# A change to a kernel

A Trainium2 kernel in raw Bass. Each change is traced through the code before it is run; then its result is given, and at the end why.

## The inputs

From the reference program:

~~~python
kernel_name = 'mk_perceiver_d2_seqx_r8_900b1e'
~~~

The reference program's inputs, by name, type and shape:

~~~text
x: float32 [16, 32, 256]
ctx_2048: float32 [16, 512, 256]
mask_BxS2_ik0: int32 [16, 512]
L0_xattn_wq: float32 [256, 256]
L0_xattn_bq: float32 [256]
L0_xattn_wkv: float32 [512, 256]
L0_xattn_bkv: float32 [512]
L0_xattn_wp: float32 [256, 256]
L0_xattn_bp: float32 [256]
L0_attn_Wq: float32 [256, 2048]
L0_attn_Wk: float32 [256, 2048]
L0_attn_Wv: float32 [256, 2048]
L0_attn_Wo: float32 [2048, 256]
L0_attn_lambda_q1: float32 [64]
L0_attn_lambda_k1: float32 [64]
L0_attn_lambda_q2: float32 [64]
L0_attn_lambda_k2: float32 [64]
L0_attn_gn_weight: float32 [2048]
L0_attn_gn_bias: float32 [2048]
L0_ffn_w_gating: float32 [2, 256, 1024]
L0_ffn_w_linear: float32 [1024, 256]
L1_xattn_Wq: float32 [256, 256]
L1_xattn_bq: float32 [256]
L1_xattn_Wk: float32 [256, 256]
L1_xattn_bk: float32 [256]
L1_xattn_Wv: float32 [256, 256]
L1_xattn_bv: float32 [256]
L1_xattn_Wo: float32 [256, 256]
L1_xattn_bo: float32 [256]
L1_xattn_ln_gamma: float32 [256]
L1_xattn_ln_beta: float32 [256]
L1_xattn_residual_scale: float32 []
L1_attn_wq_down: float32 [256, 192]
L1_attn_q_norm_w: float32 [192]
L1_attn_wq_up: float32 [192, 2048]
L1_attn_wq_rope: float32 [192, 1024]
L1_attn_wkv_down: float32 [256, 64]
L1_attn_kv_norm_w: float32 [64]
L1_attn_wkv_up: float32 [64, 4096]
L1_attn_wk_rope: float32 [256, 64]
L1_attn_wo: float32 [2048, 256]
L1_ffn_w_fc: float32 [1024, 256]
L1_ffn_w_proj: float32 [256, 1024]
~~~

## The kernel

This version passes the check below. Parts that the changes do not touch are left out, as marked.

~~~python
import concourse.bass as bass
from concourse import mybir
from contextlib import ExitStack
F32 = mybir.dt.float32
BF16 = mybir.dt.bfloat16
FP8 = mybir.dt.float8e4
I32 = mybir.dt.int32
U32 = mybir.dt.uint32
U16 = mybir.dt.uint16
ALU = mybir.AluOpType
ACT = mybir.ActivationFunctionType
AX = mybir.AxisListType
P = 128
NB = 16
SQ = 32
D = 256
NC = D // P
ROWS = NB * SQ
# ... lines 19 to 25 left out
G = H // HG
# ... lines 27 to 33 left out
def wait(eng, sem, value):
    if isinstance(value, int) and value <= 0:
        return
    eng.wait_ge(sem, value)
class Chain:
    def __init__(self, eng, sem):
        self.eng, self.sem, self.n = eng, sem, 0
    def link(self, ins):
        self.n += 1
        ins.then_inc(self.sem, 1)
        self.eng.wait_ge(self.sem, self.n)
    def mark(self, ins):
        self.n += 1
        ins.then_inc(self.sem, 1)
    def join(self, but=0):
        self.eng.wait_ge(self.sem, self.n - but)
# ... lines 50 to 90 left out
def norm_stats(nc, v, e, f, k, rows=None):
    ts = f.groups[k]
    n, a = len(ts), f.stats + 2 * ts[0]
    for t in ts:
        nc.vector.bn_stats(e.stats[:, t, :], rows(t) if rows else e.X[:, t, :]).then_inc(e.s_stats, 1)
# ... lines 96 to 99 left out
    cols = slice(ts[0], ts[-1] + 1)
    nc.vector.tensor_scalar(e.ve[:, cols], e.mv[:, cols, 1], EPS, None, ALU.add).then_inc(e.s_var, 1)
def norm_power(nc, g, e, f, k):
    cols = slice(f.groups[k][0], f.groups[k][-1] + 1)
    g.wait_ge(e.s_var, f.at + k + 1)
    nc.gpsimd.tensor_tensor(e.rstd[:, cols], e.ve[:, cols], e.neghalf[:, cols], ALU.pow).then_inc(e.s_rstd, 1)
def norm_rows(nc, v, e, f, k, signal=None, rows=None):
    v.wait_ge(e.s_rstd, f.at + k + 1)
    for t in f.groups[k]:
        nc.vector.tensor_scalar(e.Y[:, t, :], rows(t) if rows else e.X[:, t, :], e.mv[:, t, 0:1], e.rstd[:, t:t + 1],
                                ALU.subtract, ALU.mult).then_inc(e.s_y if signal is None else signal, 1)
def keep_busy(nc, e, bank, n):
    for _ in range(n):
        nc.tensor.matmul(bank[:, 0:P], e.ident, e.ident, start=True, stop=True)
# ... lines 114 to 121 left out
def norm_cols(nc, act, e, f, k, bank, dst, scale=None, saturate=None):
# ... lines 123 to 128 left out
def finish(nc, v, e, residual, f, done):
    for k in range(2):
# ... lines 131 to 133 left out
        if k:
            v.sem_inc(done, 1)
# ... lines 136 to 149 left out
def xattn(nc, e, take, sem, L0, d):
    nm, me = ("x0", X0) if L0 else ("x1", X1)
    f = e.fronts[me]
    after = e.fronts[me + 1] if me + 1 < e.stages else None
# ... lines 154 to 209 left out
    B = e.B
    U, S, O = (B[0], B[1]), (B[2], B[3], B[4], B[5]), (B[6], B[7])
    TOKENS, CHANNELS = B[2], O[0][:, D:2 * D]
    TURNB, OUTB, YB = O[1], O[0], O[1] if L0 else O[0]
# ... lines 214 to 222 left out
    def load_early(sp, n):
        cols = lambda a: a.rearrange("(c p) n -> p c n", p=P)
        sp.dma_start(wkv[:, :, 0:D], cols(d.wkT)).then_inc(s_wk, 16)
        load_ctx(sp, 0)
        sp.dma_start(wkv[:, :, D:2 * D], cols(d.wvT)).then_inc(s_kv_in, 16)
# ... lines 228 to 230 left out
    def load_rest(sp):
        cols = lambda a: a.rearrange("(c p) n -> p c n", p=P)
# ... lines 233 to 251 left out
    def separate(g, b):
        mask = e.headmask[:, HG:HG + 2] if L0 else e.headmask[:, 0:HG]
        wait(g, s_scores, 4 * (b + 1 - QBUFS))
        for h in range(NC):
            cols = qT[:, h, b * SQ:(b + 1) * SQ]
# ... lines 257 to 261 left out
    def pool(g):
# ... lines 263 to 274 left out
        for t in range(NT):
            nc.gpsimd.tensor_tensor(e.X[:, t, :], e.X[:, t, :], bo if L0 else bet, ALU.add).then_inc(s_xb, 1)
# ... lines 277 to 299 left out
    def unit_pe(pe, u):
# ... lines 301 to 304 left out
        wait(pe, s_ev[i % 2], 2 * b + i // 2)
# ... lines 306 to 323 left out
    def scores_rows(pe, b):
# ... lines 325 to 327 left out
        wait(pe, s_pT_act, 2 * b)
        wait(pe, s_pT_dve, 2 * b)
# ... lines 330 to 338 left out
    def scores_cols(pe, b, kp):
# ... lines 340 to 343 left out
        wait(pe, s_mx, 4 * b + 2 * kp - 2)
# ... lines 345 to 358 left out
    def values(pe, b, g):
        if L0:
            pe.wait_ge((s_pT_act, s_pT_dve)[g % 2], 2 * b + g // 2 + 1)
        if g == 0:
# ... lines 363 to 368 left out
            wait(pe, s_o, b - 1)
# ... lines 370 to 384 left out
    def turn_taken(pe, t):
# ... lines 386 to 388 left out
        for g in range(G):
            cols = TURNB[:, g * P:(g + 1) * P]
            if L0:
                cols = TURNB.rearrange("p (h r w) -> p h r w", h=NC, r=G)[:, :, g, :]
            last = nc.tensor.transpose(cols, oc[:, g, :], e.ident)
        last.then_inc(s_turned, 1)
    def turn_out(pe, t):
# ... lines 396 to 402 left out
        for c in range(NC):
            cols = slice(c * P, (c + 1) * P)
# ... lines 405 to 563 left out
    def exp_rows(act, b, g):
        act.wait_ge(s_mx, 4 * b + g + 1)
        wait(act, s_pT, 4 * (b - 1) + g + 1)
        nc.scalar.activation(pr[g], S[g], ACT.Exp, bias=nmx[:, g:g + 1]).then_inc(s_exp, 1)
    def exp_cols(act, b, k):
        act.wait_ge(s_mx, 4 * b + k // 2 * 2 + 2)
        if k == 0:
            wait(act, s_pv, 4 * (b - 1))
        nc.scalar.activation(pTk[b % 2][k], clip[k // 2][:, k % 2, :], ACT.Exp, bias=mb[:, b, k:k + 1],
                             scale=m01[:, b, k:k + 1]).then_inc(s_exp, 1)
    def copy_pT_act(act, b, g):
        act.wait_ge(s_pT, 4 * b + g + 1)
        wait(act, s_pv, 4 * (b - 1) + g + 1)
        nc.scalar.activation(pT[g].rearrange("p k q -> p (k q)"), S[g], ACT.Copy).then_inc(s_pT_act, 1)
    def take_out(act, b):
        act.wait_ge(s_pv, 4 * b + 4)
        u = b % BPT
        if u == 0:
            wait(act, s_turned, b // BPT)
        nc.scalar.activation(oc[:, :, u * SQ:(u + 1) * SQ], O[b % 2][:, 0:G * SQ].rearrange("p (g q) -> p g q", g=G),
                             ACT.Copy).then_inc(s_o, 1)
    def copy_out_cols(act, t):
# ... lines 586 to 588 left out
        wait(act, s_rows, t)
# ... lines 590 to 624 left out
    def act(act):
# ... lines 626 to 640 left out
        else:
            act.wait_ge(s_qT, 1)
            act.wait_ge(s_small, 1)
            nc.scalar.activation(qT[:, 0, :], B[4], ACT.Identity, bias=bs[:, 0:1], scale=DH ** -0.5).then_inc(s_qT_out, 1)
# ... lines 645 to 667 left out
    def maximum(v, b, g):
        v.wait_ge(s_scores, 4 * b + g + 1)
        nc.vector.tensor_reduce(nmx[:, g:g + 1], S[g], AX.X, ALU.max, negate=True).then_inc(s_mx, 1)
    def copy_pT_dve(v, b, g):
        v.wait_ge(s_pT, 4 * b + g + 1)
        wait(v, s_pv, 4 * (b - 1) + g + 1)
        nc.vector.tensor_copy(pT[g].rearrange("p k q -> p (k q)"), S[g]).then_inc(s_pT_dve, 1)
    def clip_cols(v, b, i):
        kp, r = i // 2, i % 2
        v.wait_ge(s_scores, 4 * b + i + 1)
        wait(v, s_exp, 4 * b + 2 * kp - 2)
# ... lines 679 to 681 left out
    def rows_ready(v, t):
# ... lines 683 to 689 left out
        else:
# ... lines 691 to 694 left out
            nc.vector.scalar_tensor_tensor(out=rc[:, 3, :], in0=rc[:, 2, :], scalar=1e-8, in1=o[:, :, DH],
                                           op0=ALU.add, op1=ALU.mult).then_inc(s_rc, 1)
# ... lines 697 to 703 left out
    def rows_whole(v, t):
# ... lines 705 to 707 left out
        if L0:
            e.ch.link(nc.vector.tensor_tensor(orow[:, t, :], orow[:, t, :], bv, ALU.add))
            whole_rows(nc, e.ch, orow[:, t:t + 1, :], 1, qx, whole[:, t:t + 1, :])
            v.sem_inc(s_or, 1)
        else:
            nc.vector.tensor_tensor(orow[:, t, :], orow[:, t, :], bv, ALU.add).then_inc(s_or, 1)
    def residual(v, t):
# ... lines 715 to 717 left out
        if L0:
# ... lines 719 to 721 left out
            nc.vector.tensor_tensor(e.X[:, t, :], orow[:, t, :], e.X[:, t, :], ALU.add).then_inc(s_res, 1)
        else:
            nc.vector.tensor_tensor(delta, OUTB[:, D:2 * D], bo, ALU.add).then_inc(s_res, 1)
    def delta_stats(v, t):
# ... lines 726 to 730 left out
        nc.vector.tensor_scalar(dve_, dmv[:, 1:2], rs2, EPS, ALU.mult, ALU.add).then_inc(s_dvar, 1)
    def delta_add(v, t):
# ... lines 733 to 736 left out
        e.ch.link(nc.vector.tensor_scalar(delta, delta, dmv[:, 0:1], drs, ALU.subtract, ALU.mult))
        e.ch.link(nc.vector.tensor_tensor(delta, delta, gam, ALU.mult))
        v.wait_ge(s_xb, t + 1)
        e.ch.link(nc.vector.tensor_tensor(e.X[:, t, :], e.X[:, t, :], delta, ALU.add))
# ... lines 741 to 784 left out
    def before_dve(v):
        v.wait_ge(s_w, 16 * n_weights)
        if not L0:
            e.ch.mark(nc.vector.tensor_scalar(m01, maski, 0.5, None, ALU.is_gt))
            e.ch.link(nc.vector.tensor_scalar(rs, rs, 0.0, 0.3, ALU.max, ALU.min))
            e.ch.mark(nc.vector.tensor_scalar(mb, m01, 50.0, -50.0, ALU.mult, ALU.add))
            e.ch.mark(nc.vector.tensor_tensor(rs2, rs, rs, ALU.mult))
            e.ch.join()
# ... lines 793 to 796 left out
    def dve(v, done):
        if L0:
# ... lines 799 to 804 left out
            e.ch.mark(nc.vector.tensor_copy(identb, e.ident))
            whole_rows(nc, e.ch, wq, NC, qq, wq8)
            v.sem_inc(s_wq, 1)
            e.ch.mark(nc.vector.tensor_scalar(swq, qq.s[:, 0:NC], DH ** -0.5, None, ALU.mult))
# ... lines 809 to 812 left out
            v.sem_inc(e.s_y, NT)
            v.wait_ge(s_wT, 1)
            nc.vector.tensor_copy(wqT.rearrange("p c n -> p (c n)"), B[2]).then_inc(s_wT_out, 1)
            whole_rows(nc, e.ch, wp, NC, qp, wp8)
            v.sem_inc(s_wq, 1)
            v.wait_ge(s_qT, 1)
            e.ch.link(nc.vector.tensor_copy(pr[0], TOKENS))
            for c in range(NC):
                v.wait_ge(s_qT, c + 1)
                nc.vector.scalar_tensor_tensor(out=qT[:, c, :], in0=B[4 + c], scalar=swq[:, c:c + 1], in1=pr[0],
                                               op0=ALU.mult, op1=ALU.mult).then_inc(s_small, 1)
            v.wait_ge(s_wT, 2)
            nc.vector.tensor_copy(wpT.rearrange("p c n -> p (c n)"), B[3]).then_inc(s_wT_out, 1)
            v.wait_ge(s_wT, 3)
            nc.vector.tensor_copy(swp, CHANNELS).then_inc(s_wT_out, 1)
        else:
            before_dve(v)
            v.wait_ge(s_qT, 2)
            nc.vector.tensor_scalar(qT[:, 1, :], B[5], bq[:, 1:2], DH ** -0.5, ALU.add, ALU.mult).then_inc(s_qT_out, 1)
# ... lines 832 to 836 left out
        last = NT - 1
# ... lines 838 to 850 left out
        v.sem_inc(done, 1)
# ... lines 852 to 861 left out
def attn(nc, e, take, sem, d):
    s_w = sem("a0_weights")
    f, after = e.fronts[A0], e.fronts[F0] if F0 < e.stages else None
# ... lines 865 to 872 left out
    wq, wk = ([take([P, NC, 2 * DV]) for _ in range(2)] for _ in range(2))
    gw, gb = take([P, H]), take([P, H])
    qT, kT = ([take([P, ROWS]) for _ in range(2)] for _ in range(2))
    va = [take([P, NT, 2 * DV]) for _ in range(2)]
    sc, ex = ([take([P, 2, NT, SQ]) for _ in range(2)] for _ in range(2))
    pr, mx, sm = take([P, NT, SQ]), take([P, 2, NT]), take([P, 2, NT])
    pT = [take([P, NT, 2 * SQ]) for _ in range(2)]
    gst, gve, grs = take([P, 2, 6]), take([P, NT]), [take([P, NT]) for _ in range(2)]
    nrm, oT = ([take([P, NT, DV]) for _ in range(2)] for _ in range(2))
    lv, lp, ls, le, nlam = take([P, 4, DA]), take([P, 2, DA]), take([P, 2]), take([P, 2]), take([P, 1])
    wmean = take([P, NC, 2])
    B = e.B
    PROJ, TB, ACC = (B[0], B[1]), B[5], (B[6], B[7])
    SC = e.psum[:, 2:4, 0:NT * SQ].rearrange("p c (t k) -> p c t k", t=NT)
    OB = e.psum[:, 2:4, P:3 * P]
    N_W = 7
    gw_scale = 1.0 - LAMBDA_INIT
    def load_early(sp):
        sp.dma_start(wv, d.L0_attn_Wv.rearrange("(c p) n -> p c n", p=P)).then_inc(s_wv, 16)
        for i, l in enumerate((d.L0_attn_lambda_q1, d.L0_attn_lambda_q2, d.L0_attn_lambda_k1, d.L0_attn_lambda_k2)):
# ... lines 893 to 903 left out
    def centre_dve(v, p):
# ... lines 905 to 907 left out
        nc.vector.tensor_reduce(wmean, w, AX.X, ALU.add).then_inc(s_centre, 1)
# ... lines 909 to 911 left out
        for c in range(NC):
            ins = nc.vector.tensor_tensor(w[:, c], w[:, c], wmean[:, c, :].unsqueeze(2).to_broadcast([P, 2, DV]), ALU.subtract)
            if c == NC - 1:
                ins.then_inc(s_centre, 1)
    def small_dve(v):
        v.wait_ge(s_small_in, 16 * 6)
        e.ch.link(nc.vector.tensor_tensor(lp, lv[:, 0:2, :], lv[:, 2:4, :], ALU.mult))
        nc.vector.tensor_reduce(ls, lp, AX.X, ALU.add).then_inc(s_lam, 1)
        e.ch.mark(nc.vector.tensor_scalar(gw, gw, gw_scale, None, ALU.mult))
        e.ch.link(nc.vector.tensor_scalar(gb, gb, gw_scale, None, ALU.mult))
        v.sem_inc(s_lam, 1)
# ... lines 923 to 937 left out
    def home(g):
        return (B[0], B[1], B[4], B[5])[g] if g < EARLY else PROJ[g % 2]
    def project_part(pe, g, cols):
        w, f = (wq, wk)[g % 2][0], slice(g // 2 * DV, (g // 2 + 1) * DV)
        for c in range(NC):
            last = nc.tensor.matmul(home(g)[:, cols], w[:, c, f], e.yT[:, c, cols], start=(c == 0), stop=(c == NC - 1))
        return last
    def project_early(pe, *numbers):
        pe.wait_ge(s_w_in[0], 32)
        for g in range(*numbers):
            project_part(pe, g, slice(0, HEAD))
    def project(pe, g):
# ... lines 950 to 952 left out
        wait(pe, s_qkv, g - 1 if g >= EARLY + 2 else g - EARLY + 1)
        bank = PROJ[g % 2]
        if j < 4:
            if j == 0:
                pe.wait_ge(s_w_in[p % 2], 32 * (p // 2 + 1))
            w, f = (wq, wk)[j % 2][p % 2], slice(j // 2 * DV, (j // 2 + 1) * DV)
# ... lines 959 to 968 left out
    def scores(pe, h):
        u = h % 2
        pe.wait_ge(s_qkv, 6 * (h // 2) + 2 * u + 2)
        wait(pe, s_sub, h)
        wait(pe, s_var, h - 1)
        for t in range(NT):
            for c in range(2):
                a = slice(DA * c, DA * c + DA)
                for k in range(BPT):
                    r = slice(t * P + k * SQ, t * P + (k + 1) * SQ)
                    last = nc.tensor.matmul(B[2 + c][k * SQ:(k + 1) * SQ, t * SQ:(t + 1) * SQ], qT[u][a, r], kT[u][a, r],
                                            start=True, stop=True)
        last.then_inc(s_scores, 1)
    def values(pe, h):
# ... lines 983 to 985 left out
        wait(pe, s_norm, h)
        pe.wait_ge(s_sub, min(h + 2, H))
        for t in range(NT):
            for r in range(2):
                a, q = slice(64 * r, 64 * r + 64), slice(t % 2 * 64, t % 2 * 64 + 64)
# ... lines 991 to 993 left out
    def turn(pe, h):
        pe.wait_ge(s_norm, h + 1)
        wait(pe, s_oT, h)
# ... lines 997 to 999 left out
    def out_rows(pe, h):
        pe.wait_ge(s_oT, h + 1)
        for t in range(NT):
            ins = nc.tensor.matmul(ACC[t // 2][:, (t % 2) * D:(t % 2 + 1) * D], oT[h % 2][:, t, :], wo[:, h, :],
# ... lines 1004 to 1009 left out
    def pe(pe):
        pe.wait_ge(e.s_yT_out, f.all)
        for g in range(EARLY):
            project_part(pe, g, slice(HEAD, ROWS)).then_inc(s_proj, 1)
# ... lines 1014 to 1040 left out
    def copy_projected(act, g):
# ... lines 1042 to 1045 left out
        if j < 4:
            wait(act, s_scores, 2 * p + j // 2 - 1)
            dst = (qT, kT)[j % 2][j // 2]
        else:
            wait(act, s_pv, 2 * p - 2)
            dst = va[p % 2][:, 2 * j - 8:2 * j - 6, :].rearrange("p t f -> p (t f)")
        nc.scalar.activation(dst, home(g), ACT.Copy).then_inc(s_qkv, 1)
    def copy_oT(act, h):
        act.wait_ge(s_turn, h + 1)
        wait(act, s_rows, 2 * (h - 1))
        nc.scalar.activation(oT[h % 2].rearrange("p t (r x) -> p r t x", r=2),
                             TB.rearrange("p (r t x) -> p r t x", r=2, t=NT), ACT.Identity,
                             bias=gb[:, h:h + 1], scale=gw[:, h:h + 1]).then_inc(s_oT, 1)
    def act(act):
# ... lines 1060 to 1062 left out
        for h in range(H):
            g = 3 * h + 2
            act.wait_ge(s_sub, h + 1)
            nc.scalar.activation(ex[h % 2], sc[h % 2], ACT.Exp, scale=DA ** -0.5).then_inc(s_exp, 1)
# ... lines 1067 to 1080 left out
    def statistics(v, h):
# ... lines 1082 to 1086 left out
        wait(v, s_rstd, h)
        m2 = gst.rearrange("p a (t k) -> p (a t) k", t=2)[:, :, 2]
        nc.vector.tensor_scalar(gve, m2, 1.0 / DV, EPS, ALU.mult, ALU.add).then_inc(s_var, 1)
    def normalise(v, h):
        v.wait_ge(s_rstd, h + 1)
        wait(v, s_turn, h - 1)
# ... lines 1093 to 1096 left out
    def softmax_top(v, h):
        u = h % 2
        v.wait_ge(s_scores, h + 1)
        nc.vector.tensor_reduce(mx, SC, AX.X, ALU.max).then_inc(s_soft, 1)
        v.wait_ge(s_soft, 5 * h + 1)
        nc.vector.tensor_tensor(sc[u], SC, mx.unsqueeze(3).to_broadcast([P, 2, NT, SQ]), ALU.subtract).then_inc(s_sub, 1)
    over_keys = lambda x: x.rearrange("p c t -> p (c t)").unsqueeze(2).to_broadcast([P, 2 * NT, SQ])
    flat = lambda x: x.rearrange("p c t k -> p (c t) k")
    def softmax_rest(v, h):
        u = h % 2
        v.wait_ge(s_exp, h + 1)
        nc.vector.tensor_reduce(sm, ex[u], AX.X, ALU.add).then_inc(s_soft, 1)
# ... lines 1109 to 1115 left out
        nc.vector.tensor_tensor(pr, ex[u][:, 0, :, :], ex[u][:, 1, :, :], ALU.add).then_inc(s_pr, 1)
        v.wait_ge(s_pr, h + 1)
        wait(v, s_pv, h - 1)
# ... lines 1119 to 1121 left out
    def dve(v, done):
        v.wait_ge(s_lamexp, 1)
        e.ch.link(nc.vector.tensor_tensor(nlam, le[:, 1:2], le[:, 0:1], ALU.subtract))
        e.ch.link(nc.vector.tensor_scalar(nlam, nlam, LAMBDA_INIT, None, ALU.subtract))
# ... lines 1126 to 1136 left out
        def residual(t):
            v.wait_ge(s_rows, 2 * (H - 1) + t // 2 + 1)
            return nc.vector.tensor_tensor(e.X[:, t, :], ACC[t // 2][:, (t % 2) * D:(t % 2 + 1) * D], e.X[:, t, :], ALU.add)
# ... lines 1140 to 1142 left out
E4M3_MIN = 2.0 ** -6
E4M3_SHIFT = 1.5 * 2.0 ** 20
def round_e4m3_f32(nc, ch, z, step, out):
    ch.link(nc.vector.tensor_scalar(step.bitcast(U32), z.bitcast(U32), 0x7F800000, None, ALU.bitwise_and))
    ch.link(nc.vector.tensor_scalar(step, step, E4M3_MIN, E4M3_SHIFT, ALU.max, ALU.mult))
    ch.link(nc.vector.tensor_tensor(z, z, step, ALU.add))
    return nc.vector.tensor_tensor(out, z, step, ALU.subtract)
HID = 1024
HT = HID // P
def ffn0(nc, e, take, sem, d):
    f, after = e.fronts[F0], e.fronts[X1] if X1 < e.stages else None
    s_w, s_w8, s_gate, s_up, s_gate_bf, s_gelu, s_up_bf, s_prod, s_act, s_rows = (
        sem(f"f0_{n}") for n in ("weights", "w8", "gate", "up", "gate_bf16", "gelu", "up_bf16", "product", "acts", "out_rows"))
    wg, wl = take([P, 2, NC, HID]), take([P, HT, D])
    wg8, wl8 = take([P, 2, NC, HID], FP8), take([P, HT, D], FP8)
    y8 = take([P, NC, ROWS], FP8)
    gb, gl, ub = ([take([P, ROWS], BF16) for _ in range(2)] for _ in range(3))
    acts = take([P, HT, ROWS], BF16)
# ... lines 1161 to 1164 left out
    B = e.B
    TB, ACC = (B[4], B[5]), (B[6], B[7])
# ... lines 1167 to 1170 left out
    def cast_act(act, k):
        if k == 4:
            act.wait_ge(s_w, 32)
        for n in {4 + i: (i,) for i in range(8)}.get(k, ()):
            part = slice(512 * n, 512 * n + 512)
            nc.scalar.activation(flat(wg8)[:, part], flat(wg)[:, part], ACT.Copy, saturate=False).then_inc(s_w8, 1)
        for n in {11: (0,), 12: (1,), 13: (2,), 14: (3,)}.get(k, ()):
            part = slice(2 * n, 2 * n + 2)
# ... lines 1179 to 1185 left out
    def gate_up(pe, h):
        if h >= HT:
            return
        for j, (signal, used) in enumerate(((s_gate, s_gate_bf), (s_up, s_up_bf))):
            wait(pe, used, h - 1)
            bank = B[2 + 2 * (h % 2) + j]
            for c in range(NC):
                last = nc.tensor.matmul(bank, wg8[:, j, c, h * P:(h + 1) * P], y8[:, c, :],
                                        start=(c == 0), stop=(c == NC - 1))
            last.then_inc(signal, 1)
    def out_rows(pe, h):
        pe.wait_ge(s_act, h + 1)
        for t in range(NT):
            ins = nc.tensor.matmul(ACC[t // 2][:, (t % 2) * D:(t % 2 + 1) * D], acts[:, h, t * P:(t + 1) * P], wl8[:, h, :],
                                   start=(h == 0 and t % 2 == 0), stop=(h == HT - 1 and t % 2 == 1))
# ... lines 1201 to 1204 left out
    def pe(pe):
# ... lines 1206 to 1212 left out
        for h in range(HT):
# ... lines 1214 to 1218 left out
        for h in range(HT - 2, HT):
            for u in units(17 - HT + h):
# ... lines 1221 to 1224 left out
    def act(act):
        for u in units(6):
            e.phases[X1].unit_act(act, u)
        for k in range(2):
            norm_cols(nc, act, e, f, k, TB[k], y8, saturate=False)
        for h in range(HT):
            act.wait_ge(s_gate, h + 1)
            nc.scalar.activation(gb[h % 2], B[2 + 2 * (h % 2)], ACT.Copy).then_inc(s_gate_bf, 1)
            act.wait_ge(s_up, h + 1)
            wait(act, s_prod, h - 1)
            nc.scalar.activation(ub[h % 2], B[3 + 2 * (h % 2)], ACT.Copy).then_inc(s_up_bf, 1)
            act.wait_ge(s_gate_bf, h + 1)
            nc.scalar.activation(gl[h % 2], gb[h % 2], ACT.Gelu_apprx_tanh).then_inc(s_gelu, 1)
            for u in units(7 + h):
                e.phases[X1].unit_act(act, u)
        for u in units(15, 16, 17, 18, 19):
            e.phases[X1].unit_act(act, u)
    def dve(v, done):
        for h in range(HT):
            a, step, shifted = acts[:, h, :], steps[h % 2], shifts[h % 2]
            v.wait_ge(s_up_bf, h + 1)
            v.wait_ge(s_gelu, h + 1)
            nc.vector.tensor_tensor(a, gl[h % 2], ub[h % 2], ALU.mult).then_inc(s_prod, 1)
            v.wait_ge(s_prod, h + 1)
            e.ch.link(nc.vector.tensor_scalar(step.bitcast(U16), a.bitcast(U16), 0x7F80, None, ALU.bitwise_and))
            e.ch.link(nc.vector.tensor_scalar(step, step, E4M3_MIN, E4M3_SHIFT, ALU.max, ALU.mult))
            e.ch.link(nc.vector.tensor_tensor(shifted, a, step, ALU.add))
            nc.vector.tensor_tensor(a, shifted, step, ALU.subtract).then_inc(s_act, 1)
        for k in range(2):
            v.wait_ge(s_rows, 2 * (HT - 1) + k + 1)
            e.ch.mark(nc.vector.tensor_copy(rows16[:, 2 * k:2 * k + 2, :].rearrange("p t n -> p (t n)"), ACC[k]))
        e.ch.join()
        finish(nc, v, e, lambda t: nc.vector.tensor_tensor(e.X[:, t, :], e.X[:, t, :], rows16[:, t, :], ALU.add), after, done)
    return Named(load=load, pool=pool, pe=pe, act=act, dve=dve, cast_act=cast_act)
RMAX = bass.bass_isa.ReduceOp.max
FP8_MAX = 448.0
HALF_MIN = E4M3_MIN
HALF_SHIFT = 1.5 * 2.0 ** 13
def ffn1(nc, e, take, sem, d):
    f = e.fronts[F1]
    s_w, s_m, s_all, s_h, s_relu, s_y8, s_scale, s_top, s_z, s_h8, s_rows, s_final = (
        sem(f"f1_{n}") for n in ("weights", "max", "all_max", "hidden", "relu", "y8", "scale", "hidden_max",
                                 "scaled", "hidden8", "out_rows", "final"))
    s_kept = sem("f1_x_kept")
    wf, wp = take([P, NC, HID], segment=0), take([P, HT, D], segment=0)
    wf8, wp8 = take([P, NC, HID], BF16, segment=0), take([P, HT, D], BF16, segment=0)
    wide = lambda *a, **k: take(*a, segment=1, **k)
    wstep = take([P, 512], segment=0)
    wmx, mx, amax, scale, inv, both = (take([P, 4], segment=0) for _ in range(6))
    step = wide([P, 2, NC, 2 * P])
    z1 = wide([P, NC, ROWS])
    y8 = wide([P, NC, ROWS], BF16)
    hid = wide([P, HT, ROWS])
    high8 = z1.rearrange("p c n -> p (c n)").bitcast(FP8).rearrange("p (h n) -> p h n", h=HT)
# ... lines 1279 to 1287 stand in the diff
        sp.dma_start(wf, d.L1_ffn_w_fcT.rearrange("(c p) n -> p c n", p=P)).then_inc(s_w, 16)
        sp.dma_start(wp, d.L1_ffn_w_projT.rearrange("(c p) n -> p c n", p=P)).then_inc(s_w, 16)
    def make_scale(v, i):
        e.ch.link(nc.vector.tensor_scalar(scale[:, i:i + 1], amax[:, i:i + 1], 1.0 / FP8_MAX, 1e-6, ALU.mult, ALU.max))
        e.ch.link(nc.vector.reciprocal(inv[:, i:i + 1], scale[:, i:i + 1]))
    def weights_dve(v, k):
        if k == 0:
            v.wait_ge(s_w, 32)
        if k < 4:
            w = flat((wf, wp)[k // 2])[:, k % 2 * 1024:k % 2 * 1024 + 1024]
            e.ch.link(nc.vector.tensor_reduce(wmx[:, k:k + 1], w, AX.X, ALU.max, apply_absolute_value=True))
            if k == 3:
                for i in range(2):
                    e.ch.mark(nc.vector.tensor_tensor(mx[:, F_ + i:F_ + i + 1], wmx[:, 2 * i:2 * i + 1],
                                                      wmx[:, 2 * i + 1:2 * i + 2], ALU.max))
                e.ch.join()
                v.sem_inc(s_m, 1)
        elif 6 <= k < 14:
            i, a = (k - 6) // 4, (k - 6) % 4 * 512
            if k == 6:
                v.wait_ge(s_all, 1)
                make_scale(v, F_), make_scale(v, P_)
            w = flat((wf, wp)[i])[:, a:a + 512]
            e.ch.link(nc.vector.tensor_scalar(w, w, inv[:, F_ + i:F_ + i + 1], None, ALU.mult))
            e.ch.link(round_e4m3_f32(nc, e.ch, w, wstep, flat((wf8, wp8)[i])[:, a:a + 512]))
    def weights_pool(g):
        g.wait_ge(s_m, 1)
        nc.gpsimd.partition_all_reduce(amax[:, F_:F_ + 2], mx[:, F_:F_ + 2], P, RMAX).then_inc(s_all, 1)
    def pool(g):
        pass
    def top_pe(pe, i):
        pe.wait_ge(s_m, 2 + i)
        nc.tensor.transpose(TOP[i][:, 0:P], spread, e.ident).then_inc(s_all, 1)
    def pe(pe):
        keep_busy(nc, e, B[3], 5)
        for k in range(2):
            norm_turn(nc, pe, e, f, k, B[k])
# ... lines 1325 to 1340 stand in the diff
                    continue
                pe.wait_ge(s_h8, max(2 * h, 1) if part is high8 else min(2 * h + 1, 2 * HT))
                for t in range(NT):
                    ins = nc.tensor.matmul(ACC[t // 2][:, (t % 2) * D:(t % 2 + 1) * D], part[:, i, t * P:(t + 1) * P], wp8[:, i, :],
                                           start=(first and t % 2 == 0), stop=(final and t % 2 == 1))
                    if final and t % 2:
                        ins.then_inc(s_rows, 1)
    def act(act):
        for k in range(2):
            act.wait_ge(e.s_y, f.y + 2 * k + 2)
            nc.scalar.activation(flat(e.X[:, 2 * k:2 * k + 2, :]), ACC[k], ACT.Copy).then_inc(s_kept, 1)
# ... lines 1352 to 1362 stand in the diff
    def all_max(v, i):
        nc.vector.tensor_copy(spread, mx[:, i:i + 1].to_broadcast([P, P])).then_inc(s_m, 1)
        n = 0 if i == X_ else 1
# ... lines 1366 to 1389 stand in the diff
            v.wait_ge(e.s_y, f.y + 2 * k + 2)
            e.ch.mark(nc.vector.tensor_reduce(hmx[:, k:k + 1], flat(e.Y[:, 2 * k:2 * k + 2, :]), AX.X, ALU.max,
                                              apply_absolute_value=True))
        e.ch.join()
# ... lines 1394 to 1413 stand in the diff
                                                 in1=scale[:, P_:P_ + 1], op0=ALU.mult, op1=ALU.mult))
        for h in range(HT + 1):
            if h < HT:
                u = h % 3
                v.wait_ge(s_z, h + 1)
                nc.vector.tensor_scalar(high8[:, h, :], z[u], HALF_MIN, None, ALU.max, saturate=False).then_inc(s_h8, 1)
                wait(v, s_h8, 2 * h - 3)
                e.ch.mark(nc.vector.tensor_scalar(low[u], z[u], HALF_MIN, HALF_SHIFT, ALU.min, ALU.add))
            if h:
                u = (h - 1) % 3
                e.ch.join(1 if h < HT else 0)
                nc.vector.tensor_scalar(low8[:, h - 1, :], low[u], HALF_SHIFT + HALF_MIN, None, ALU.subtract).then_inc(s_h8, 1)
        for t in range(NT):
            v.wait_ge(s_rows, t // 2 + 1)
            v.wait_ge(s_kept, 2)
            nc.vector.scalar_tensor_tensor(out=e.X[:, t, :], in0=ACC[t // 2][:, (t % 2) * D:(t % 2 + 1) * D],
                                           scalar=both[:, 1:2], in1=e.X[:, t, :], op0=ALU.mult, op1=ALU.add)\
              .then_inc(s_final, 1)
        v.sem_inc(done, 1)
    def store(sp, out):
        for t in range(NT):
            sp.wait_ge(s_final, t + 1)
            sp.dma_start(out[t * P:(t + 1) * P, :], e.X[:, t, :]).then_inc(e.s_done, 16)
    return Named(load=load, pool=pool, pe=pe, act=act, dve=dve, weights_dve=weights_dve, weights_pool=weights_pool, store=store)
NOPE, ROPE, VDIM = 128, 64, 128
HR = ROPE // 2
QR, KR = 192, 64
QR1 = QR - P
DW = QR + KR + 3 * ROPE
MLA_EPS = 1e-6
def mla(nc, e, take, sem, d):
    f, after = e.fronts[M1], e.fronts[F1] if F1 < e.stages else None
    (s_w, s_head_in, s_down, s_sq, s_ms, s_rms, s_lat, s_cols, s_qc_act, s_qc_dve, s_kv_act, s_kv_dve, s_mask) = (
        sem(f"m1_{n}") for n in ("weights", "heads_in", "down", "squares", "mean_sq", "rms", "latent_rows", "latent_cols",
                                 "qcT_act", "qcT_dve", "kvT_act", "kvT_dve", "mask"))
    (s_prep, s_wf, s_q, s_rope, s_scores, s_sub, s_exp, s_soft, s_pr, s_pT, s_pv, s_oT, s_rows) = (
        sem(f"m1_{n}") for n in ("fold", "fold_act", "queries", "rope", "scores", "sub", "exp", "softmax",
                                 "probs", "pT", "pv", "oT", "out_rows"))
    early = lambda shape, dt=F32: take(shape, dt, segment=None)
    late = lambda shape, dt=F32: take(shape, dt, segment=2)
    heads = early([P, H * (QR + 2 * KR + D)])
# ... lines 1455 to 1469 left out
    both, turned = ([[place(4 * u + 2 * k + i) for i in range(2)] for u in range(3)] for k in range(2))
    oT = [place(12 + u) for u in range(2)]
    sc, ex = ([late([P, 2, NT, SQ]) for _ in range(2)] for _ in range(2))
    pr, mx, sm = late([P, 2, NT, 2, SQ]), late([P, 2, NT]), late([P, 2, NT])
    smp = late([P, 2 * NT, 2])
    pT = [late([P, 2, NT, 2 * SQ]) for _ in range(2)]
    B = e.B
    FOLD, DOWN, QB, ACC = (B[0], B[1]), (B[2], B[3], B[4], B[5]), (B[0], B[1], B[5]), (B[6], B[7])
    HEAD, LAST = (0, 1, 2), (NT - 1,)
    head, last = slice(0, LAST[0] * P), slice(LAST[0] * P, ROWS)
    LAT = ([B[i][:, head] for i in (7, 6, 2, 3)],
           [B[i][:, a * P:(a + 1) * P] for i, a in ((5, 0), (0, 0), (5, 1), (0, 1))])
    OB = e.psum[:, 2:4, 0:2 * P]
    SC = B[4][:, 0:2 * NT * SQ].rearrange("p (c t k) -> p c t k", c=2, t=NT)
    N_W, N_HEADS = 13, 9
    SCALE = (NOPE + ROPE) ** -0.5
    half = lambda r: slice(64 * r, 64 * r + 64)
    def load(sp):
        cols = lambda a: a.rearrange("(c p) n -> p c n", p=P)
        rope_of = lambda i: d.wq_rope_halves[P:QR, :].rearrange("p (j i w) -> p i j w", i=2, w=ROPE)[:, i]
        loads = [(wd[:, :, 0:QR], cols(d.L1_attn_wq_down)), (wd[:, :, QR:QR + KR], cols(d.L1_attn_wkv_down)),
                 (wd[:, :, QR + KR:], cols(d.wk_rope_turned)),
# ... lines 1492 to 1503 left out
    def load_heads(sp, k):
        n = slice(k * H // 2, (k + 1) * H // 2)
# ... lines 1506 to 1508 left out
    def load_out(sp, k):
        n = slice(k * H // 2, (k + 1) * H // 2)
        sp.dma_start(wo[:, n, :], d.L1_attn_wo.rearrange("(h p) n -> p h n", p=P)[:, n, :]).then_inc(s_head_in, 16)
    def mean_power(g, ts):
        at = slice(ts[0], ts[-1] + 1)
# ... lines 1514 to 1524 left out
    def fold_bank(j):
        return FOLD[j % 2] if j < PAIRS - 1 else B[4]
    def fold(pe, j):
# ... lines 1528 to 1530 left out
        wait(pe, s_wf, 3 * min(j - 1, PAIRS - 3))
# ... lines 1532 to 1559 left out
    def turn_latents(pe, ts):
        k = 0 if ts is HEAD else 1
        pe.wait_ge(s_lat, k + 1)
        for t in ts:
            r = slice((t - ts[0]) * P, (t - ts[0] + 1) * P)
# ... lines 1565 to 1570 left out
    def queries(pe, j, i):
        n = 2 * j + i
        if i < 2:
            wait(pe, s_rope, 2 * (n - 2))
# ... lines 1575 to 1580 left out
    def scores(pe, j):
        u = j % 3
        pe.wait_ge(s_rope, 4 * j + 4)
        wait(pe, s_sub, j)
        nc.tensor.matmul(B[4][:, 0:2 * NT * SQ], identm[half(0), 0, :],
                         identm[half(0), 1, :].unsqueeze(1).to_broadcast([64, 2, NT * SQ]), start=True, stop=False)
        for t in range(NT):
            for i, rows in enumerate((slice(0, P), half(1))):
                for c in range(2):
                    for k in range(BPT):
                        r = slice(t * P + k * SQ, t * P + (k + 1) * SQ)
                        last = nc.tensor.matmul(SC[k * SQ:(k + 1) * SQ, c, t, :],
                                                (both, turned)[i][u][c][rows, r], kT[rows, i, r],
                                                start=False, stop=(i == 1 and t == NT - 1 and c == 1))
        last.then_inc(s_scores, 1)
    def values(pe, j):
        u = j % 2
        pe.wait_ge(s_pT, j + 1)
        wait(pe, s_oT, j)
# ... lines 1600 to 1605 left out
    def out_rows(pe, j, *banks):
        pe.wait_ge(s_oT, j + 1)
        for k in banks:
            for t in range(2 * k, 2 * k + 2):
                last = nc.tensor.matmul(ACC[k][:, (t % 2) * D:(t % 2 + 1) * D], oT[j % 2][:, t * P:(t + 1) * P], wvo[:, j, :],
                                        start=(j == 0 and t % 2 == 0), stop=(j == PAIRS - 1 and t % 2 == 1))
            last.then_inc(s_rows, 1)
    def add_rows(pe, k):
        if after:
            for t in (2 * k, 2 * k + 1):
                nc.tensor.matmul(e.ACC[k][:, (t % 2) * D:(t % 2 + 1) * D], e.ident, e.X[:, t, :], start=False, stop=False)
# ... lines 1617 to 1650 left out
    def squares(act, t):
        act.wait_ge(s_down, t + 1)
        for i, (a, b) in enumerate(((0, QR), (QR, QR + KR))):
# ... lines 1654 to 1665 left out
    def copy_latents(act, k):
        act.wait_ge(s_cols, k + 1)
        cols = (head, last)[k]
        nc.scalar.activation(qcT[:, 0, cols], LAT[k][0], ACT.Identity, scale=qnw[:, 0:1]).then_inc(s_qc_act, 1)
        nc.scalar.activation(kT[:, 0, cols], LAT[k][2], ACT.Identity, scale=vhalf).then_inc(s_kv_act, 1)
    def copy_oT(act, j):
        act.wait_ge(s_pv, j + 1)
        wait(act, s_rows, 2 * (j - 1))
        nc.scalar.activation(oT[j % 2].rearrange("p (t r x) -> p r t x", r=2, x=64),
                             OB.rearrange("p r (t x) -> p r t x", x=64), ACT.Identity, scale=vvec).then_inc(s_oT, 1)
    def act(act):
# ... lines 1677 to 1680 left out
        for j in range(PAIRS):
            act.wait_ge(s_sub, j + 1)
            nc.scalar.activation(ex[j % 2], sc[j % 2], ACT.Exp, scale=SCALE).then_inc(s_exp, 1)
# ... lines 1684 to 1686 left out
    def rotate(v, j, i):
# ... lines 1688 to 1691 left out
        wait(v, s_scores, j - 2)
        blocks = lambda x: x.rearrange("p (n q) -> p n q", q=SQ)
        for k, rows in enumerate((slice(0, P), half(1))):
            w = rows.stop - rows.start
            nc.vector.tensor_tensor(blocks((both, turned)[k][j % 3][i][rows]), blocks(QB[n % 3][rows]),
                                    rope[rows, k, :].unsqueeze(1).to_broadcast([w, NB, SQ]), ALU.mult).then_inc(s_rope, 1)
    def softmax(v, j):
# ... lines 1699 to 1702 left out
        nc.vector.tensor_reduce(mx, SC, AX.X, ALU.max).then_inc(s_soft, 1)
        v.wait_ge(s_soft, 4 * j + 1)
        nc.vector.tensor_tensor(sc[u], SC, over_keys(mx), ALU.subtract).then_inc(s_sub, 1)
        v.wait_ge(s_exp, j + 1)
        nc.vector.tensor_reduce(sm, ex[u], AX.X, ALU.add).then_inc(s_soft, 1)
# ... lines 1708 to 1717 left out
        wait(v, s_pv, j - 1)
# ... lines 1719 to 1721 left out
    def rope_rows(v, ts):
        n, at = len(ts), slice(ts[0], ts[-1] + 1)
        v.wait_ge(s_sq, 2 * (ts[-1] + 1))
        for dst, table, a in ((t1, cosr, QR + KR), (t2, sinr, QR + KR + ROPE)):
            e.ch.mark(nc.vector.tensor_tensor(dst[:, at, :], e.psum[:, 2 + ts[0]:3 + ts[-1], a:a + 2 * ROPE],
                                              table.unsqueeze(1).to_broadcast([P, n, 2 * ROPE]), ALU.mult))
        e.ch.join()
        e.ch.mark(nc.vector.tensor_tensor(krow[:, at, KR:], t1[:, at, :], t2[:, at, :], ALU.add))
    def mean_squares(v, ts):
        at = slice(ts[0], ts[-1] + 1)
        v.wait_ge(s_sq, 2 * (ts[-1] + 1))
        for i, n in enumerate((QR, KR)):
            e.ch.mark(nc.vector.tensor_scalar(ms[:, at, i], ss[:, at, i], 1.0 / n, MLA_EPS, ALU.mult, ALU.add))
        e.ch.join()
        v.sem_inc(s_ms, 1)
    def latent_rows(v, ts):
        n, at = len(ts), slice(ts[0], ts[-1] + 1)
        v.wait_ge(s_rms, 1 if ts is HEAD else 2)
        e.ch.mark(nc.vector.tensor_tensor(qc[:, at, :], e.psum[:, 2 + ts[0]:3 + ts[-1], 0:QR],
                                          rr[:, at, 0].unsqueeze(2).to_broadcast([P, n, QR]), ALU.mult))
        e.ch.mark(nc.vector.tensor_tensor(krow[:, at, 0:KR], e.psum[:, 2 + ts[0]:3 + ts[-1], QR:QR + KR],
# ... lines 1743 to 1753 left out
    def turned_latents(v, k):
        v.wait_ge(s_cols, k + 1)
        cols = (head, last)[k]
        nc.vector.tensor_scalar(qcT[:, 1, cols], LAT[k][1], qnw[:, 1:2], None, ALU.mult).then_inc(s_qc_dve, 1)
        nc.vector.tensor_copy(kT[:, 1, cols], LAT[k][3]).then_inc(s_kv_dve, 1)
    def dve(v, done):
        rope_rows(v, (1, 2))
        e.ch.join()
        v.sem_inc(s_lat, 1)
# ... lines 1763 to 1765 left out
        e.ch.join()
        v.sem_inc(s_lat, 1)
# ... lines 1768 to 1773 left out
        if after:
            for k in range(2):
                v.wait_ge(s_rows, 2 * (PAIRS - 1) + k + 1)
                if k:
                    v.sem_inc(done, 1)
                norm_stats(nc, v, e, after, k, e.sums)
            return
        def residual(t):
            v.wait_ge(s_rows, 2 * (PAIRS - 1) + t // 2 + 1)
            return nc.vector.tensor_tensor(e.X[:, t, :], ACC[t // 2][:, (t % 2) * D:(t % 2 + 1) * D], e.X[:, t, :], ALU.add)
# ... lines 1784 to 1786 left out
def first_busy(nc, e, bank, n):
    for _ in range(n):
        nc.tensor.matmul(bank, e.neghalf[:, 0:1].to_broadcast([P, P]), e.neghalf[:, 0:1].to_broadcast([P, 512]),
                         start=True, stop=True)
def build(nc, d, out, stages=6):
    with ExitStack() as ctx:
        def sb(name, shape, dt=F32):
            return ctx.enter_context(nc.sbuf_tensor(name, shape, dt))
        def sem(name):
            return ctx.enter_context(nc.semaphore(name))
        psum = ctx.enter_context(nc.psum_tensor("psum", [P, 8, 512], F32))
        arena = sb("arena", [P, WORDS])
        neghalf, warm = sb("neg_half", [P, 2 * NT]), sb("act_warm", [P, 2 * NT])[:, :]
        e = Named(
            X=sb("x_rows", [P, NT, D])[:, :, :], Y=sb("y_rows", [P, NT, D])[:, :, :],
# ... lines 1802 to 1808 left out
            psum=psum, B=[psum[:, i, :] for i in range(8)], ACC=(psum[:, 6, :], psum[:, 7, :]),
            sums=lambda t: psum[:, 6 + t // 2, (t % 2) * D:(t % 2 + 1) * D], stages=stages, fronts=[Front(i) for i in range(6)])
# ... lines 1811 to 1814 left out
        for i, make in enumerate(PHASES[:stages]):
            phases.append(make(nc, e, Arena(arena, *REGIONS[i]).take, sem, d))
# ... lines 1817 to 1820 left out
        def _(sp):
            phases[X0].load_early(sp, 1)
            sp.dma_start(e.X, d.x.rearrange("(t p) d -> p t d", p=P)).then_inc(s_x, 16)
# ... lines 1824 to 1867 left out
            else:
                sp.wait_ge(done[-1], 1)
                sp.dma_start(out.rearrange("(t p) d -> p t d", p=P), e.X).then_inc(e.s_done, 16)
                sp.wait_ge(e.s_done, 16)
        @block.gpsimd
        def _(g):
            nc.gpsimd.memset(e.neghalf2, -0.5).then_inc(s_half, 1)
            g.wait_ge(s_half, 1)
            for i, phase in enumerate(phases):
# ... lines 1877 to 1880 left out
        def _(pe):
            pe.wait_ge(s_half, 1)
            first_busy(nc, e, e.B[5], 3)
            for i, phase in enumerate(phases):
# ... lines 1885 to 1888 left out
        def _(act):
            act.wait_ge(s_half, 1)
            nc.scalar.activation(warm, e.neghalf2, ACT.Identity)
            for i, phase in enumerate(phases):
# ... lines 1893 to 1896 left out
        def _(v):
            e["ch"] = Chain(v, s_chain)
            v.wait_ge(s_x, 16)
            for i, phase in enumerate(phases):
# ... lines 1901 to 1956 left out
~~~

## The check

Each version is built for the chip and then run in the instruction-level simulator with its race detector on. The run must end, and the outputs must be finite and agree with the reference within bounds. A version can fail by a data race, a semaphore race, a deadlock, NaN or inf, wrong values, a read of memory that it has not written, or a refusal by the build. The simulator fills memory that was never written with NaN and refuses most reads of bytes that still belong to an earlier tile. The race detector takes semaphore waits and drains, with what follows from them, as order. Queue order serves between TensorE's matmuls and transposes, except in the row-tile case below; on another engine it does not order a compute instruction's write after an earlier compute instruction's read, whatever the distance. It also counts as data races, when nothing orders them, two engines on one PSUM bank and 32-partition quadrant, reads included; two matmuls from different row tiles of one tiling mode into one bank and quadrant; and two Pool instructions in which different Q7 cores both read or both write the same 16 partitions, the cores being counted from each operand's start partition. A wait on an engine's compute instruction covers its earlier compute instructions. Most reads of SBUF or PSUM bytes last written under another tensor's name are refused, padding included.

## Change 1, to the kernel above

~~~diff
--- before.py
+++ after.py
@@ -1279,9 +1279,16 @@
     low8 = wide([P, HT, ROWS], BF16)
     z = [wide([P, ROWS]) for _ in range(3)]
     low = [wide([P, ROWS]) for _ in range(3)]
-    hmx, spread = wide([P, HT]), wide([P, P])
+    hmx, toroot, spread = wide([P, HT // 2]), wide([P, 1]), wide([P, P])
     B = e.B
-    TOP, ACC = (B[2], B[0]), (B[6], B[7])
+    TOP, ACC = (B[2], B[2]), (B[6], B[7])
+    HALF = 2 * P
+    HB = (B[2], B[3], B[4], B[5], B[0], B[1], B[6], B[7])
+    READ_FIRST = HT // 2
+    PAIR = (e.psum[:, 2:4, :], e.psum[:, 4:6, :], e.psum[:, 0:2, :], e.psum[:, 6:8, :])
+    def hidden(q):
+        k, m = divmod(q, HT // 2)
+        return hid[:, 2 * m:2 * m + 2, k * HALF:(k + 1) * HALF]
     X_, F_, P_, H_ = 0, 1, 2, 3
     flat = lambda a: a.rearrange("p a n -> p (a n)")
     def load(sp):
@@ -1325,16 +1332,20 @@
             keep_busy(nc, e, B[3], 1)
         top_pe(pe, 0)
         keep_busy(nc, e, B[3], 20)
-        pe.wait_ge(s_y8, 1)
-        for h in range(HT):
-            wait(pe, s_relu, h - 3)
-            wait(pe, s_top, h - 3)
-            for c in range(NC):
-                last = nc.tensor.matmul(B[2 + h % 4], wf8[:, c, h * P:(h + 1) * P], y8[:, c, :],
-                                        start=(c == 0), stop=(c == NC - 1))
+        pe.wait_ge(s_kept, 2)
+        for q in range(HT):
+            k, m = divmod(q, HT // 2)
+            pe.wait_ge(s_y8, k + 1)
+            for i in range(2):
+                h = 2 * m + i
+                for c in range(NC):
+                    last = nc.tensor.matmul(HB[q][:, i * HALF:(i + 1) * HALF], wf8[:, c, h * P:(h + 1) * P],
+                                            y8[:, c, k * HALF:(k + 1) * HALF], start=(c == 0), stop=(c == NC - 1))
             last.then_inc(s_h, 1)
+        pe.wait_ge(s_relu, READ_FIRST)
+        pe.wait_ge(s_top, READ_FIRST // 2)
         top_pe(pe, 1)
-        keep_busy(nc, e, B[1], 9)
+        keep_busy(nc, e, HB[1], 9)
         for h in range(HT + 1):
             for part, i, first, final in ((high8, h, h == 0, False), (low8, h - 1, False, h == HT)):
                 if not 0 <= i < HT:
@@ -1352,11 +1363,15 @@
         act.wait_ge(s_scale, 1)
         for k in range(2):
             norm_cols(nc, act, e, f, k, B[k], z1, scale=inv[:, X_:X_ + 1])
-        for h in range(HT):
-            act.wait_ge(s_h, h + 1)
-            act.wait_ge(s_top, h + 1)
-            nc.scalar.activation(hid[:, h, :], B[2 + h % 4], ACT.Relu, scale=both[:, 0:1]).then_inc(s_relu, 1)
         act.wait_ge(s_scale, 2)
+        for q in range(HT):
+            act.wait_ge(s_h, q + 1)
+            if q >= READ_FIRST:
+                act.wait_ge(s_top, q // 2 + 1)
+            nc.scalar.activation(hidden(q), HB[q].rearrange("p (i n) -> p i n", i=2), ACT.Relu, scale=both[:, 0:1])\
+              .then_inc(s_relu, 1)
+        act.wait_ge(s_relu, HT)
+        act.wait_ge(s_scale, 3)
         for h in range(HT):
             wait(act, s_h8, 2 * h - 3)
             nc.scalar.activation(z[h % 3], hid[:, h, :], ACT.Square, scale=both[:, 2:3]).then_inc(s_z, 1)
@@ -1366,24 +1381,14 @@
         v.wait_ge(s_all, 2 + n)
         e.ch.link(nc.vector.tensor_reduce(amax[:, i:i + 1], TOP[n][:, 0:P], AX.X, ALU.max))
     def round_rows(v):
-        parts = []
         for k in range(2):
-            cols = slice(k * 2 * P, (k + 1) * 2 * P)
-            parts.append((z1[:, :, cols], step[:, k], y8[:, :, cols]))
-        for k, (x, st, _) in enumerate(parts):
+            cols = slice(k * HALF, (k + 1) * HALF)
+            x, st = z1[:, :, cols], step[:, k]
             v.wait_ge(e.s_yT_out, f.at + k + 1)
-            e.ch.mark(nc.vector.tensor_scalar(st.bitcast(U32), x.bitcast(U32), 0x7F800000, None, ALU.bitwise_and))
-        for x, st, _ in parts:
-            e.ch.join(1)
-            e.ch.mark(nc.vector.tensor_scalar(st, st, E4M3_MIN, E4M3_SHIFT, ALU.max, ALU.mult))
-        for x, st, _ in parts:
-            e.ch.join(1)
-            e.ch.mark(nc.vector.tensor_tensor(x, x, st, ALU.add))
-        for x, st, y in parts:
-            e.ch.join(1)
-            e.ch.mark(nc.vector.tensor_tensor(y, x, st, ALU.subtract))
-        e.ch.join()
-        v.sem_inc(s_y8, 1)
+            e.ch.link(nc.vector.tensor_scalar(st.bitcast(U32), x.bitcast(U32), 0x7F800000, None, ALU.bitwise_and))
+            e.ch.link(nc.vector.tensor_scalar(st, st, E4M3_MIN, E4M3_SHIFT, ALU.max, ALU.mult))
+            e.ch.link(nc.vector.tensor_tensor(x, x, st, ALU.add))
+            nc.vector.tensor_tensor(y8[:, :, cols], x, st, ALU.subtract).then_inc(s_y8, 1)
     def dve(v, done):
         for k in range(2):
             norm_rows(nc, v, e, f, k, rows=e.sums)
@@ -1394,20 +1399,25 @@
         e.ch.link(nc.vector.tensor_tensor(mx[:, X_:X_ + 1], hmx[:, 0:1], hmx[:, 1:2], ALU.max))
         all_max(v, X_)
         make_scale(v, X_)
-        e.ch.link(nc.vector.tensor_tensor(both[:, 0:1], scale[:, X_:X_ + 1], scale[:, F_:F_ + 1], ALU.mult))
         v.sem_inc(s_scale, 1)
+        nc.vector.tensor_tensor(both[:, 0:1], scale[:, X_:X_ + 1], scale[:, F_:F_ + 1], ALU.mult).then_inc(s_scale, 1)
         round_rows(v)
-        for h in range(HT):
-            v.wait_ge(s_h, h + 1)
-            nc.vector.tensor_reduce(hmx[:, h:h + 1], B[2 + h % 4], AX.X, ALU.max).then_inc(s_top, 1)
-        v.wait_ge(s_top, HT)
+        v.wait_ge(s_scale, 2)
+        e.ch.link(nc.vector.tensor_scalar(toroot, both[:, 0:1], (2.0 / FP8_MAX) ** 0.5, None, ALU.mult))
+        for j in range(HT // 2):
+            if j < READ_FIRST // 2:
+                v.wait_ge(s_relu, 2 * j + 2)
+            else:
+                v.wait_ge(s_h, 2 * j + 2)
+            nc.vector.tensor_reduce(hmx[:, j:j + 1], PAIR[j], AX.XY, ALU.max).then_inc(s_top, 1)
+        v.wait_ge(s_top, HT // 2)
         e.ch.link(nc.vector.tensor_reduce(mx[:, H_:H_ + 1], hmx, AX.X, ALU.max))
         all_max(v, H_)
         a, root = amax[:, H_:H_ + 1], both[:, 2:3]
-        e.ch.link(nc.vector.tensor_scalar(a, a, 0.0, both[:, 0:1], ALU.max, ALU.mult))
-        e.ch.link(nc.vector.tensor_scalar(root, a, (2.0 / FP8_MAX) ** 0.5, (2.0 * 1e-6) ** 0.5, ALU.mult, ALU.max))
+        e.ch.link(nc.vector.tensor_scalar(root, a, toroot, (2.0 * 1e-6) ** 0.5, ALU.mult, ALU.max))
         e.ch.link(nc.vector.reciprocal(root, root))
         v.sem_inc(s_scale, 1)
+        e.ch.link(nc.vector.tensor_scalar(a, a, 0.0, both[:, 0:1], ALU.max, ALU.mult))
         e.ch.link(nc.vector.tensor_tensor(a, a, a, ALU.mult))
         e.ch.link(nc.vector.tensor_scalar(scale[:, H_:H_ + 1], a, 1.0 / FP8_MAX, 1e-6, ALU.mult, ALU.max))
         e.ch.mark(nc.vector.scalar_tensor_tensor(out=both[:, 1:2], in0=scale[:, H_:H_ + 1], scalar=2.0,
~~~

### Trace

1. Hunks in order.
   - Declarations: `hmx` shrinks to [P, 4], `toroot` [P, 1] is new, `TOP` becomes (B2, B2), and `HB`, `PAIR`, `READ_FIRST` = 4 and `hidden(q)` are added.
   - PE: the hidden matmuls go to eight banks, half the columns per step. They wait on `s_kept` and `s_y8`, the old `s_relu`/`s_top` slot waits are gone, new waits stand before `top_pe(pe, 1)`, and `keep_busy` uses B3.
   - ACT: Relu runs per q, with waits on `s_scale` 2 and 3 and on `s_relu`.
   - `round_rows`: each half becomes its own chain, with `s_y8` counted twice.
   - DVE: `both[:, 0:1]` signals `s_scale`, `toroot` is formed, four pair maxima replace eight, and `root` is computed before `a` is rescaled.

2. Do the index maps agree? `HB = (B[2], B[3], B[4], B[5], B[0], B[1], B[6], B[7])`, and `PAIR` is banks 2-3, 4-5, 0-1, 6-7, so PAIR[j] equals HB[2j] and HB[2j+1].
   - q=0: k=0, m=0; h=0 goes to B2 columns 0:256 and h=1 to 256:512. `hidden(0)` is hid[:, 0:2, 0:256].
   - q=5: k=1, m=1; h=2, 3 into B1. `hidden(5)` is hid[:, 2:4, 256:512].
   - q=7: h=6, 7 into B7, stored to hid[:, 6:8, 256:512].

   All of `hid` is written, and the two-half rearrangement matches the matmul columns.

3. Two groups share each bank. Does the second `start=(c == 0)` damage the first? The PSUM page of the Trainium skill says the first matmul of a group clears bits over the whole 2 KiB bank, but not data. Group i=0 runs c=0 and c=1 to its end before i=1 starts, and nothing adds to it afterwards. Its sums stay. Each output is 256 fp32 columns within one bank.

4. Are the banks free when PE writes them?
   - B2 held `top_pe(pe, 0)`. DVE reads it in `all_max(v, X_)` under `e.ch.link`, before `round_rows`, so `pe.wait_ge(s_y8, k + 1)` covers that read.
   - B3 held only PE's own fill matmuls. B4 and B5 were already targets of this loop.
   - B0 and B1 are read by ACT in `norm_cols`. At q=4, k=1, so PE needs `s_y8` 2; DVE reaches it only after `v.wait_ge(e.s_yT_out, f.at + k + 1)` with k=1. The increment in `norm_cols` is in left-out lines, but that semaphore already guarded z1.
   - B6 and B7 hold the rows read by DVE `norm_rows(..., rows=e.sums)` and by ACT's copy into `e.X`. The copies wait on `e.s_y` f.y+2 and f.y+4, hence on the DVE reads, and then raise `s_kept`. `pe.wait_ge(s_kept, 2)` therefore covers both readers.

5. Can ACT and DVE meet on one bank?
   - j=0: `v.wait_ge(s_relu, 2 * j + 2)` = 2, so ACT has finished B2 and B3. j=1 waits for 4, finishing B4 and B5.
   - j=2: DVE waits `s_h` 6 and reads B0 and B1; ACT at q=4 waits `s_top` 3, which is j=2's increment. j=3 waits `s_h` 8; q=6 and 7 wait `s_top` 4.

   While DVE reads 2-3, ACT can be at 4-5. While DVE reads 0-1, ACT is at most waiting. No bank is shared at once. Each `s_h` value is reached by ordered matmuls of PE alone.

6. Is there a cycle? ACT q=0..3 need `s_h` 1..4 and `s_scale` 2, the latter raised by DVE before `round_rows`. DVE j=0, 1 need those four Relus, j=2 needs `s_h` 6, and PE's eight steps wait on no Relu at all. ACT q=4 then needs j=2. After the eight steps PE waits `s_relu` 4 and `s_top` 2, both reachable, then `s_m` 3 from `all_max(v, H_)`. ACT's `s_scale` 3 follows DVE's reciprocal, which needs `s_all` 3 from PE's second top transpose. Every step advances.

7. Second top transpose into B2 and the B3 filler: the old readers are ACT q=0, 1 and DVE j=0. `pe.wait_ge(s_relu, READ_FIRST)` and `pe.wait_ge(s_top, READ_FIRST // 2)` close both. DVE reads the result from TOP[1] = B2 after `s_all` 3, and the filler writes only B3 meanwhile. `spread` is rewritten only after DVE's first wait on `s_all` 2, hence after PE's first read.

8. Output rows reuse B6 and B7. The first needs `s_h8` 1, hence `s_z` 1, which ACT issues after `act.wait_ge(s_relu, HT)`. DVE's j=3 maximum precedes that through `s_top` 4. Nothing of the hidden sums remains in use.

9. `round_rows` without joins: each step is linked, halves of z1, `step` and `y8` are disjoint, and the last subtract carries `s_y8`. Could the later write of `high8` over z1 run against the unlinked final read for k=1? DVE passes `s_h` 6 at j=2, which PE raises only after `s_y8` 2. The following chain links add order too. Covered.

10. ACT's `hid` is written by Relu and read by Square on the same engine; queue order would not suffice, and `act.wait_ge(s_relu, HT)` supplies the wait. `both[:, 0:1]` is read by Relu after `s_scale` 2 and by DVE after `v.wait_ge(s_scale, 2)`. Do the `s_scale` increments mix? The sequencer increment comes first, then the tensor instruction on the same queue, then DVE itself waits for 2 before the third. Value 1 belongs to the linked `make_scale`, so `inv` is ready.

11. Arithmetic: formerly root = max(max(amax,0)·both·c, floor). Now `toroot` = both·c and root = max(amax·toroot, floor). With both positive, a negative amax yields the floor either way, so only rounding differs. `a` is clamped and scaled after `root` is linked, before squaring; the value is the same. `toroot` as a [P, 1] fp32 scalar beside an immediate is legal under the Trainium skill's scalar operand rules.

12. `AX.XY` on [P, 2, 512] gives [P, 1]: one PSUM input, SBUF output, free-axis reduction. `hmx[:, 0:1]` is rewritten after its earlier reader was linked. All four columns are written before `v.wait_ge(s_top, HT // 2)` and the final reduction. Space shrinks: 16 bytes are removed and 4 added, apart from any padding in left-out allocation lines.

13. No fault was found. The riskiest access is PE's write to B6 and B7 over the retained rows, closed by `pe.wait_ge(s_kept, 2)`; next is the split reader order, closed by the `s_relu` and `s_top` waits. The remaining doubt is in the left-out `norm_cols` and allocator lines. The version is expected to pass.

Verdict before the run: it passes the check (chance of passing: 87 in 100).

### Result

The version passed the check. It also gave the right result on a Trainium2 chip.

## Why change 1 passed

A near version failed with a data race:

~~~text
RaceCondition: Single-core race (core 0)
READ(arena) without proper synchronization with prior op WRITE(arena) which is Activation instruction #480, but this READ is only synchronized with Activation instructions through #479.
Prior Instruction I-7627 : ACT Activation wait:S[f1_hidden_max]>=3 out=[dt.float32@arena_set+29316:[[49400, 128], [512, 2], [1, 256]]] in=[dt.float32@psum_set:[[4096, 128], [1, 512]], 0, dt.float32@arena_set+49132:[[49400, 128], [1, 1]], 0] func=ActivationFunctionType.Relu  update:S[f1_relu]++1
[cut]
~~~

From that version to this one:

~~~diff
--- before.py
+++ after.py
@@ -1371,4 +1371,5 @@
             nc.scalar.activation(hidden(q), HB[q].rearrange("p (i n) -> p i n", i=2), ACT.Relu, scale=both[:, 0:1])\
               .then_inc(s_relu, 1)
+        act.wait_ge(s_relu, HT)
         act.wait_ge(s_scale, 3)
         for h in range(HT):
~~~

The place where the near version broke is ACT's move from Relu to Square. Relu now fills `hid` by halves: `hidden(q)` gives `hid[:, 0:2, 0:256]` at q=0 and `hid[:, 0:2, 256:512]` at q=4. The first Square reads `hid[:, 0, :]`, so it needs both.

Without `act.wait_ge(s_relu, HT)`, what stands before that Square is `act.wait_ge(s_scale, 3)`. DVE raises that value after `v.wait_ge(s_relu, 2 * j + 2)`, which reaches 4 at j=1. For j=2 and j=3 it waits on `s_h`, so `s_scale` 3 carries Relus q=0 to q=3 only.

The near version's message fits. The writer is a Relu that waits for `f1_hidden_max` >= 3 and reads PSUM at offset 0, which is q=4 on B[0]. Its output is two rows of 256. The read was synchronized only through the instruction before it. The reader is cut off; it is likely the h=0 Square, whose `wait(act, s_h8, 2 * h - 3)` is skipped.

The deciding rule comes from the message: this read of `arena` needed a wait covering the earlier ACT write. The added line waits for all eight Relus. The PSUM side is kept by the `s_relu` and `s_top` waits, with `s_kept` guarding the rows in B[6] and B[7].

The trace in hindsight. Step 10 decided it: it named the Relu-to-Square read of `hid` and the line `act.wait_ge(s_relu, HT)`, and the near version's race confirms that line is needed. Step 13 ranked the PSUM write to B6 and B7 as the riskiest access, while the near run broke at `hid`; dropping `s_kept` was not run. Step 4 on `norm_cols` and step 12 on allocation padding rested on left-out lines; the pass settles both for the simulator. The stated correct result on a Trainium2 chip is separate evidence.

To carry over. When a producer loop is re-cut so that one later read spans outputs of two iterations, check that the consumer's wait covers the last of them, and follow any semaphore relayed through another engine to the exact count it carries.
